# Pool engine's residual add reads the staged copy of x; staging ring primed before the loop, with its waits and counts renumbered

A Trainium2 kernel in raw Bass, reviewed for correctness before it was run.

## The reference

~~~python
import numpy as np
import jax
import jax.numpy as jnp
def _softmax(x, axis=-1):
    return jax.nn.softmax(x, axis=axis)
def _gelu(x):
    return jax.nn.gelu(x, approximate=True)
def _silu(x):
    return jax.nn.silu(x)
def _sigmoid(x):
    return jax.nn.sigmoid(x)
def _layernorm(x, axis=-1, eps=1e-05):
    m = jnp.mean(x, axis=axis, keepdims=True)
    v = jnp.var(x, axis=axis, keepdims=True)
    return (x - m) / jnp.sqrt(v + eps)
def _scatter_add(tgt, idx, src, axis=0):
    return tgt.at[idx].add(src)
def _segment_sum(src, seg, n):
    return jax.ops.segment_sum(src, seg, n)
kernel_name = 'mk_cond_resid_d2_seqx_r4_ab7e6a'
def setup_inputs(seed: int=0):
    np.random.seed(seed)
    _w = jnp.asarray
    def _rec_inputs():
        import jax
        import jax.numpy as jnp
        _rk = jax.random.key(seed)
        x = -0.000125 + 0.9999 * jax.random.normal(jax.random.fold_in(_rk, 1), (8, 256, 256), jnp.float32)
        _lenS = 256 - jax.random.randint(jax.random.fold_in(_rk, 7), (8,), 0, max(1, 256 // 4) + 1, jnp.int32)
        _lenS2 = 256 - jax.random.randint(jax.random.fold_in(_rk, 8), (8,), 0, max(1, 256 // 4) + 1, jnp.int32)
        cond_1024 = -0.00493535 + 1.00056 * jax.random.normal(jax.random.fold_in(_rk, 11), (8, 256), jnp.float32)
        return (x, cond_1024)
    x, cond_1024 = _rec_inputs()
    def _L0_cond_setup():
        import jax, jax.numpy as jnp
        import numpy as np
        N, T, D, H = (64, 128, 256, 256)
        key = jax.random.key(seed)
        k1, k2, k3, k4 = jax.random.split(key, 4)
        x = jax.random.normal(k1, (N, T, D), dtype=jnp.float32)
        h0 = jax.random.normal(k2, (N, H), dtype=jnp.float32)
        Wx = jax.random.normal(k3, (D, H), dtype=jnp.float32) / np.sqrt(D)
        Wh = jax.random.normal(k4, (H, H), dtype=jnp.float32) / np.sqrt(H)
        b = jnp.zeros((H,), dtype=jnp.float32)
        return {'x': x, 'h0': h0, 'Wx': Wx, 'Wh': Wh, 'b': b}
    _L0_cond_all = _L0_cond_setup()
    _L0_cond_in = {k: v for k, v in _L0_cond_all.items() if k in ('Wx', 'Wh', 'b')}
    del _L0_cond_all
    def _L1_cond_setup():
        import jax, jax.numpy as jnp
        import numpy as np
        import math
        D = 256
        H = 256
        key = jax.random.key(seed)
        k1, k2, k3, k4 = jax.random.split(key, 4)
        x = jax.random.normal(k1, (64, 128, D), dtype=jnp.float32)
        h0 = jax.random.normal(k2, (64, H), dtype=jnp.float32)
        Wx = jax.random.normal(k3, (D, 4 * H), dtype=jnp.float32) / math.sqrt(D)
        Wh = jax.random.normal(k4, (H, 4 * H), dtype=jnp.float32) / math.sqrt(H)
        b = jnp.zeros((4 * H,), dtype=jnp.float32)
        return {'x': x, 'h0': h0, 'Wx': Wx, 'Wh': Wh, 'b': b}
    _L1_cond_all = _L1_cond_setup()
    _L1_cond_in = {k: v for k, v in _L1_cond_all.items() if k in ('Wx', 'Wh', 'b')}
    del _L1_cond_all
    return {'x': x, 'cond_1024': cond_1024, 'L0_cond_Wx': _L0_cond_in['Wx'], 'L0_cond_Wh': _L0_cond_in['Wh'], 'L0_cond_b': _L0_cond_in['b'], 'L1_cond_Wx': _L1_cond_in['Wx'], 'L1_cond_Wh': _L1_cond_in['Wh'], 'L1_cond_b': _L1_cond_in['b']}
def reference(x, cond_1024, L0_cond_Wx, L0_cond_Wh, L0_cond_b, L1_cond_Wx, L1_cond_Wh, L1_cond_b):
    import jax
    import jax.numpy as jnp
    def _L0_cond_ref(x, h0, Wx, Wh, b):
        import jax, jax.numpy as jnp
        import numpy as np
        N, T, D, H = (64, 128, 256, 256)
        xW = jnp.einsum('ntd,dh->nth', x, Wx) + b
        xW_t = jnp.swapaxes(xW, 0, 1)
        def step(prev_h, xw):
            next_h = jnp.tanh(prev_h @ Wh + xw)
            return (next_h, next_h)
        _, h_t = jax.lax.scan(step, h0, xW_t)
        return jnp.swapaxes(h_t, 0, 1)
    def _L1_cond_ref(x, h0, Wx, Wh, b):
        import jax, jax.numpy as jnp
        import numpy as np
        import math
        D = 256
        H = 256
        xz = jnp.einsum('ntd,dk->ntk', x, Wx) + b
        c0 = jnp.zeros_like(h0)
        def step(carry, xz_t):
            prev_h, prev_c = carry
            z = xz_t + prev_h @ Wh
            ai, af, ao, ag = jnp.split(z, 4, axis=1)
            i = jax.nn.sigmoid(ai)
            f = jax.nn.sigmoid(af)
            o = jax.nn.sigmoid(ao)
            g = jnp.tanh(ag)
            next_c = f * prev_c + i * g
            next_h = o * jnp.tanh(next_c)
            return ((next_h, next_c), next_h)
        _, hs = jax.lax.scan(step, (h0, c0), jnp.swapaxes(xz, 0, 1))
        return jnp.swapaxes(hs, 0, 1)
    x = x + _L0_cond_ref(x, cond_1024, L0_cond_Wx, L0_cond_Wh, L0_cond_b)
    x = x + _L1_cond_ref(x, cond_1024, L1_cond_Wx, L1_cond_Wh, L1_cond_b)
    return x
_drawn_inputs = setup_inputs
def setup_inputs(seed=0):
    import zlib
    import numpy as np
    out = dict(_drawn_inputs(seed))
    spreads = {'L0_cond_b': (0.0, 0.1), 'L1_cond_b': (0.0, 0.285)}
    factors = {}
    for name, (base, spread) in spreads.items():
        noise = np.random.default_rng([zlib.crc32(name.encode()), seed]).standard_normal(out[name].shape)
        drawn = base * np.exp(spread * noise) if base else spread * noise
        out[name] = jnp.asarray(drawn.astype(out[name].dtype))
    for name, factor in factors.items():
        out[name] = (out[name] * factor).astype(out[name].dtype)
    return out
~~~

## The kernel before

This version passed the check below.

~~~python
import concourse.bass as bass
from concourse import mybir
from contextlib import ExitStack
BATCH, T, D = 8, 256, 256
GATES = 4
TILES, LANES = 4, 32
HALVES = D // (TILES * LANES)
F = HALVES * LANES
PHASES = LANES // BATCH
GROUPS = T // PHASES
BLOCKS = GATES * HALVES
RING = 2
STEPS = RING * PHASES
LEAD = 2
LOOP_GROUPS = GROUPS - 2 * RING
def two_layer_program(nc, x, cond, rnn_wx_d, rnn_wh_d, rnn_b_d, lstm_wx_d, lstm_wh_d, lstm_b_d, out):
    fp32 = mybir.dt.float32
    ALU = mybir.AluOpType
    TANH = mybir.ActivationFunctionType.Tanh
    COPY = mybir.ActivationFunctionType.Copy
    ctx = ExitStack()
    with ctx:
        def sbuf(name, shape):
            return ctx.enter_context(nc.sbuf_tensor(name, shape, fp32))
        def sem(name):
            return ctx.enter_context(nc.semaphore(name))
        rnn_wx = sbuf("rnn_wx", [128, HALVES, TILES, F])
        rnn_wh = sbuf("rnn_wh", [128, HALVES, TILES, F])
        lstm_wx = sbuf("lstm_wx", [128, HALVES, TILES, GATES * F])
        lstm_wh = sbuf("lstm_wh", [128, HALVES, TILES, GATES * F])
        rnn_b = sbuf("rnn_b", [128, TILES, F])
        lstm_b = sbuf("lstm_b", [128, TILES, GATES * F])
        ones = sbuf("ones", [128, LANES])
        x_down = sbuf("x_down", [128, GROUPS, HALVES, LANES])
        cond_down = sbuf("cond_down", [128, HALVES, BATCH])
        x_in = sbuf("x_in", [128, RING, HALVES, LANES])
        x1_in = sbuf("x1_in", [128, RING, HALVES, LANES])
        rnn_h = sbuf("rnn_h", [128, STEPS, HALVES, LANES])
        lstm_h = sbuf("lstm_h", [128, PHASES, HALVES, LANES])
        rnn_z = sbuf("rnn_z", [128, HALVES, LANES])
        lstm_z = sbuf("lstm_z", [128, BLOCKS, LANES])
        gates = sbuf("gates", [128, BLOCKS + HALVES, BATCH])
        terms = sbuf("terms", [128, 2 * HALVES, BATCH])
        tanh_c = sbuf("tanh_c", [128, HALVES, BATCH])
        y_down = sbuf("y_down", [128, RING, HALVES, LANES])
        rnn_acc = [ctx.enter_context(nc.psum_tensor(f"rnn_acc{r}", [128, 512], fp32)) for r in range(RING)]
        lstm_acc = [ctx.enter_context(nc.psum_tensor(f"lstm_acc{r}", [128, 512], fp32)) for r in range(RING)]
        x_loaded = sem("x_loaded")
        x_rest_loaded = sem("x_rest_loaded")
        cond_loaded = sem("cond_loaded")
        rnn_wx_loaded = sem("rnn_wx_loaded")
        rnn_wh_loaded = sem("rnn_wh_loaded")
        lstm_wx_loaded = sem("lstm_wx_loaded")
        lstm_wh_loaded = sem("lstm_wh_loaded")
        rnn_b_loaded = sem("rnn_b_loaded")
        lstm_b_loaded = sem("lstm_b_loaded")
        stored = [sem(f"stored{r}") for r in range(RING)]
        bias_zeroed = sem("bias_zeroed")
        ones_ready = sem("ones_ready")
        rnn_h_zeroed = sem("rnn_h_zeroed")
        lstm_h_zeroed = sem("lstm_h_zeroed")
        lstm_b_scaled = sem("lstm_b_scaled")
        lstm_wx_scaled = sem("lstm_wx_scaled")
        lstm_wh_scaled = sem("lstm_wh_scaled")
        rnn_z_ready = sem("rnn_z_ready")
        rnn_z_turned = sem("rnn_z_turned")
        rnn_h_ready = sem("rnn_h_ready")
        x1_ready = sem("x1_ready")
        lstm_z_ready = sem("lstm_z_ready")
        lstm_z_turned = sem("lstm_z_turned")
        gates_ready = sem("gates_ready")
        terms_ready = sem("terms_ready")
        c_ready = sem("c_ready")
        tanh_c_ready = sem("tanh_c_ready")
        lstm_h_ready = sem("lstm_h_ready")
        y_ready = sem("y_ready")
        x_in_ready = sem("x_in_ready")
        FIRST_X = RING + 1
        def cols(p):
            return slice(BATCH * (p % PHASES), BATCH * (p % PHASES + 1))
        block = ctx.enter_context(nc.Block())
        @block.sync
        def _(sp):
            sp.dma_start(x_down[:, 0:FIRST_X], x[:, 0:FIRST_X]).then_inc(x_loaded, 16)
            sp.dma_start(rnn_wx[:], rnn_wx_d).then_inc(rnn_wx_loaded, 16)
            sp.dma_start(rnn_wh[:], rnn_wh_d).then_inc(rnn_wh_loaded, 16)
            sp.wait_ge(bias_zeroed, 2)
            sp.dma_start(rnn_b[0:1], rnn_b_d).then_inc(rnn_b_loaded, 16)
            sp.dma_start(lstm_b[0:1], lstm_b_d).then_inc(lstm_b_loaded, 16)
            sp.dma_start(x_down[:, FIRST_X:GROUPS], x[:, FIRST_X:GROUPS]).then_inc(x_rest_loaded, 16)
            def store(g, r):
                sp.wait_ge(y_ready, g * PHASES + PHASES)
                sp.dma_start(out[:, bass.ds(g, 1)], y_down[:, r:r + 1]).then_inc(stored[r], 16)
            with sp.Fori(0, GROUPS // RING) as n:
                for r in range(RING):
                    store(n * RING + r, r)
            for r in range(RING):
                sp.wait_ge(stored[r], 16 * GROUPS // RING)
        @block.gpsimd
        def _(pool):
            nc.gpsimd.memset(rnn_b[:], 0.0).then_inc(bias_zeroed, 1)
            nc.gpsimd.memset(lstm_b[:], 0.0).then_inc(bias_zeroed, 1)
            def add_x1(g, r, p, slot):
                nc.gpsimd.tensor_tensor(x1_in[:, r, :, cols(p)],
                                        x_down[:, bass.ds(g, 1), :, cols(p)].rearrange("q o k c -> q (o k) c"),
                                        rnn_h[:, slot, :, cols(p + 1)], ALU.add).then_inc(x1_ready, 1)
            def copy_x(g, r):
                nc.gpsimd.tensor_copy(x_in[:, r], x_down[:, bass.ds(g, 1)].rearrange("q o k c -> q (o k) c")) \
                    .then_inc(x_in_ready, 1)
            def period(g, r, rnn=True, next_x=True):
                for p in range(PHASES):
                    if rnn:
                        pool.wait_ge(rnn_h_ready, (g + LEAD) * PHASES + p + 2)
                        pool.wait_ge(y_ready, g * PHASES + p + 1)
                        add_x1(g + LEAD, r, p, (PHASES * r + p + 1) % STEPS)
                    if next_x and p == 0:
                        copy_x(g + LEAD + 1, (r + LEAD + 1) % RING)
            pool.wait_ge(x_loaded, 16)
            for g in range(LEAD):
                for p in range(PHASES):
                    pool.wait_ge(rnn_h_ready, g * PHASES + p + 2)
                    add_x1(g, g, p, (PHASES * g + p + 1) % STEPS)
            pool.wait_ge(x_rest_loaded, 16)
            with pool.Fori(0, LOOP_GROUPS // RING) as n:
                for r in range(RING):
                    period(n * RING + r, r)
            for g in range(LOOP_GROUPS, GROUPS - LEAD):
                period(g, g % RING, next_x=g + LEAD + 1 < GROUPS)
        @block.scalar
        def _(act):
            act.dma_start(cond_down[:], cond).then_inc(cond_loaded, 16)
            act.dma_start(lstm_wx[:], lstm_wx_d).then_inc(lstm_wx_loaded, 16)
            act.dma_start(lstm_wh[:], lstm_wh_d).then_inc(lstm_wh_loaded, 16)
            act.wait_ge(cond_loaded, 16)
            act.wait_ge(rnn_h_zeroed, 1)
            nc.scalar.activation(rnn_h[:, 0, :, cols(0)], cond_down[:], COPY).then_inc(rnn_h_ready, 1)
            def rnn_tanh(s, r, p):
                slot = (PHASES * r + p + 1) % STEPS
                act.wait_ge(rnn_z_turned, s + 1)
                nc.scalar.activation(rnn_h[:, slot, :, cols(p + 1)], rnn_z[:, :, cols(p)], TANH) \
                    .then_inc(rnn_h_ready, 1)
            def period(g, r, rnn=True):
                for p in range(PHASES):
                    t = g * PHASES + p
                    act.wait_ge(lstm_z_turned, t + 1)
                    nc.scalar.activation(gates[:, 0:BLOCKS], lstm_z[:, :, cols(p)], TANH).then_inc(gates_ready, 1)
                    act.wait_ge(c_ready, t + 2)
                    nc.scalar.activation(tanh_c[:], gates[:, BLOCKS:], TANH, scale=0.5).then_inc(tanh_c_ready, 1)
                    if rnn:
                        rnn_tanh((g + LEAD) * PHASES + p, r, p)
            for s in range(STEPS):
                rnn_tanh(s, s // PHASES, s % PHASES)
            with act.Fori(0, LOOP_GROUPS // RING) as n:
                for r in range(RING):
                    period(n * RING + r, r)
            for g in range(LOOP_GROUPS, GROUPS):
                period(g, g % RING, rnn=g + LEAD < GROUPS)
        @block.vector
        def _(dve):
            nc.vector.memset(rnn_h[:], 0.0).then_inc(rnn_h_zeroed, 1)
            nc.vector.memset(ones[:], 0.0).then_inc(ones_ready, 1)
            dve.wait_ge(ones_ready, 1)
            nc.vector.memset(ones[0:1], 1.0).then_inc(ones_ready, 1)
            nc.vector.memset(lstm_h[:], 0.0).then_inc(lstm_h_zeroed, 1)
            nc.vector.memset(gates[:, BLOCKS:], 0.0).then_inc(c_ready, 1)
            dve.wait_ge(cond_loaded, 16)
            dve.wait_ge(lstm_h_zeroed, 1)
            nc.vector.tensor_scalar(lstm_h[:, 0, :, cols(0)], cond_down[:], 2.0, None, ALU.mult).then_inc(lstm_h_ready, 1)
            def rnn_turn(s, r):
                dve.wait_ge(rnn_z_ready, s + 1)
                nc.vector.transpose(rnn_z[:].rearrange("q k c -> q (k c)"), rnn_acc[r][:, 0:F]).then_inc(rnn_z_turned, 1)
            def scale(w, sigmoid, tanh, signal):
                view = w.rearrange("q (j n) -> q j n", j=TILES)
                nc.vector.tensor_scalar(view[:, :, 0:3 * F], view[:, :, 0:3 * F], sigmoid, None, ALU.mult) \
                    .then_inc(signal, 1)
                if tanh != 1.0:
                    nc.vector.tensor_scalar(view[:, :, 3 * F:], view[:, :, 3 * F:], tanh, None, ALU.mult) \
                        .then_inc(signal, 1)
            def period(n, g, r, rnn=True):
                for p in range(PHASES):
                    t = g * PHASES + p
                    dve.wait_ge(lstm_z_ready, t + 1)
                    nc.vector.transpose(lstm_z[:].rearrange("q k c -> q (k c)"), lstm_acc[r][:, 0:GATES * F]) \
                        .then_inc(lstm_z_turned, 1)
                    dve.wait_ge(gates_ready, t + 1)
                    nc.vector.scalar_tensor_tensor(out=terms[:], in0=gates[:, 0:2 * HALVES], scalar=1.0,
                                                   in1=gates[:, 3 * HALVES:5 * HALVES],
                                                   op0=ALU.add, op1=ALU.mult).then_inc(terms_ready, 1)
                    dve.wait_ge(terms_ready, t + 1)
                    nc.vector.scalar_tensor_tensor(out=gates[:, BLOCKS:], in0=terms[:, HALVES:], scalar=0.5,
                                                   in1=terms[:, 0:HALVES],
                                                   op0=ALU.mult, op1=ALU.add).then_inc(c_ready, 1)
                    dve.wait_ge(tanh_c_ready, t + 1)
                    h = lstm_h[:, (p + 1) % PHASES, :, cols(p + 1)]
                    nc.vector.scalar_tensor_tensor(out=h, in0=gates[:, 2 * HALVES:3 * HALVES], scalar=1.0,
                                                   in1=tanh_c[:], op0=ALU.add, op1=ALU.mult).then_inc(lstm_h_ready, 1)
                    if p == 0:
                        dve.wait_ge(stored[r], n * 16)
                    dve.wait_ge(lstm_h_ready, t + 2)
                    dve.wait_ge(x1_ready, t + 1)
                    nc.vector.scalar_tensor_tensor(out=y_down[:, r, :, cols(p)], in0=h, scalar=0.5,
                                                   in1=x1_in[:, r, :, cols(p)],
                                                   op0=ALU.mult, op1=ALU.add).then_inc(y_ready, 1)
                    if rnn:
                        rnn_turn((g + LEAD) * PHASES + p, r)
            for s in range(STEPS):
                rnn_turn(s, s // PHASES)
                if s == 0:
                    dve.wait_ge(lstm_wx_loaded, 16)
                    for k in range(HALVES):
                        scale(lstm_wx[:, k].rearrange("q j n -> q (j n)"), 0.5, 1.0, lstm_wx_scaled)
                if s == 1:
                    dve.wait_ge(lstm_b_loaded, 16)
                    scale(lstm_b[:].rearrange("q j n -> q (j n)"), 0.5, 1.0, lstm_b_scaled)
                if s == 2:
                    dve.wait_ge(lstm_wh_loaded, 16)
                    for k in range(HALVES):
                        scale(lstm_wh[:, k].rearrange("q j n -> q (j n)"), 0.25, 0.5, lstm_wh_scaled)
            with dve.Fori(0, LOOP_GROUPS // RING) as n:
                for r in range(RING):
                    period(n, n * RING + r, r)
            for g in range(LOOP_GROUPS, GROUPS):
                period(g // RING, g, g % RING, rnn=g + LEAD < GROUPS)
        @block.tensor
        def _(pe):
            def add_product(acc, stationary, moving, start=False):
                m, n = stationary.shape[-1], moving.shape[-1]
                for j in range(TILES):
                    last = nc.tensor.matmul(acc[LANES * j:LANES * j + m, 0:n], stationary, moving[:, j],
                                            start=start, stop=True, skip_group_check=True,
                                            tile_position=(0, LANES * j))
                return last
            def rnn_input(g, r, stationary):
                add_product(rnn_acc[r], ones[:], rnn_b[:], start=True)
                for k in range(HALVES):
                    add_product(rnn_acc[r], stationary[:, k], rnn_wx[:, k])
            def rnn_step(s, r, p):
                slot, m = PHASES * r + p, BATCH * (p + 1)
                pe.wait_ge(rnn_h_ready, s + 1)
                for k in range(HALVES):
                    last = add_product(rnn_acc[r], rnn_h[:, slot, k, 0:m], rnn_wh[:, k])
                last.then_inc(rnn_z_ready, 1)
            def lstm_input(piece, r):
                if piece == 0:
                    add_product(lstm_acc[r], ones[:], lstm_b[:], start=True)
                else:
                    add_product(lstm_acc[r], x1_in[:, r, piece - 1], lstm_wx[:, piece - 1])
            def lstm_step(t, r, p):
                m = BATCH * (p + 1)
                pe.wait_ge(lstm_h_ready, t + 1)
                for k in range(HALVES):
                    last = add_product(lstm_acc[r], lstm_h[:, p, k, 0:m], lstm_wh[:, k])
                last.then_inc(lstm_z_ready, 1)
            def period(g, r, rnn=True, next_rnn=True, next_lstm=True):
                nxt = (r + 1) % RING
                for p in range(PHASES):
                    lstm_step(g * PHASES + p, r, p)
                    if rnn:
                        rnn_step((g + LEAD) * PHASES + p, r, p)
                    if next_lstm and p <= HALVES:
                        if p == 1:
                            pe.wait_ge(x1_ready, (g + 2) * PHASES)
                        lstm_input(p, nxt)
                    if next_rnn and p == PHASES - 1:
                        pe.wait_ge(x_in_ready, g + 1)
                        rnn_input(g + LEAD + 1, nxt, x_in[:, nxt])
            pe.wait_ge(ones_ready, 2)
            pe.wait_ge(rnn_b_loaded, 16)
            pe.wait_ge(x_loaded, 16)
            pe.wait_ge(rnn_wx_loaded, 16)
            rnn_input(0, 0, x_down[:, 0])
            pe.wait_ge(rnn_wh_loaded, 16)
            for s in range(STEPS):
                rnn_step(s, s // PHASES, s % PHASES)
                if s == 0:
                    rnn_input(1, 1, x_down[:, 1])
                if s == PHASES:
                    rnn_input(2, 0, x_down[:, 2])
                    pe.wait_ge(lstm_b_scaled, 1)
                    lstm_input(0, 0)
                    pe.wait_ge(lstm_wx_scaled, HALVES)
                if s == PHASES + 1:
                    pe.wait_ge(x1_ready, PHASES)
                    lstm_input(1, 0)
                    lstm_input(2, 0)
            pe.wait_ge(lstm_wh_scaled, 2 * HALVES)
            with pe.Fori(0, LOOP_GROUPS // RING) as n:
                for r in range(RING):
                    period(n * RING + r, r)
            for g in range(LOOP_GROUPS, GROUPS):
                period(g, g % RING, rnn=g + LEAD < GROUPS, next_rnn=g + LEAD + 1 < GROUPS,
                       next_lstm=g + 1 < GROUPS)
def kernel(x, cond_1024, L0_cond_Wx, L0_cond_Wh, L0_cond_b, L1_cond_Wx, L1_cond_Wh, L1_cond_b):
    import numpy as np
    import concourse.bacc as bacc
    from concourse.bass_utils import run_bass_kernel_spmd
    def down(a, lead):
        return a.reshape(TILES, HALVES, LANES, *a.shape[1:]).swapaxes(1, 2).reshape(TILES * LANES, HALVES, *a.shape[1:])
    def by_tile(w):
        lead = w.shape[:-1]
        return np.moveaxis(w.reshape(*lead, -1, TILES, F), -2, -3).reshape(*lead, TILES, -1)
    def weights(w):
        return by_tile(down(np.asarray(w), 0))
    xt = np.asarray(x).reshape(BATCH, GROUPS, PHASES, D).transpose(3, 1, 2, 0).reshape(D, GROUPS, LANES)
    arrays = {
        "x": down(xt, 0).transpose(0, 2, 1, 3),
        "cond": down(np.asarray(cond_1024).T, 0),
        "rnn_wx": weights(L0_cond_Wx), "rnn_wh": weights(L0_cond_Wh),
        "rnn_b": by_tile(np.asarray(L0_cond_b)[None]),
        "lstm_wx": weights(L1_cond_Wx), "lstm_wh": weights(L1_cond_Wh),
        "lstm_b": by_tile(np.asarray(L1_cond_b)[None]),
    }
    arrays = {f"{name}_dram": np.ascontiguousarray(a) for name, a in arrays.items()}
    nc = bacc.Bacc("TRN2", target_bir_lowering=False, num_devices=1)
    args = [nc.dram_tensor(name, a.shape, mybir.dt.from_np(a.dtype), kind="ExternalInput").ap()
            for name, a in arrays.items()]
    out = nc.dram_tensor("y_dram", (TILES * LANES, GROUPS, HALVES, LANES), mybir.dt.float32, kind="ExternalOutput").ap()
    two_layer_program(nc, *args, out)
    got = run_bass_kernel_spmd(nc, [arrays], core_ids=[0]).results[0]["y_dram"]
    got = got.reshape(TILES, LANES, GROUPS, HALVES, PHASES, BATCH).transpose(5, 2, 4, 0, 3, 1)
    return np.ascontiguousarray(got.reshape(BATCH, T, D))
~~~

## The change

Inside the loop, Pool's residual add for layer one reads the static staging buffer `x_in` instead of addressing `x_down` at a run-time group, so only the staging copy still needs a dynamic address. Group `LEAD` is staged once before the loop, so that every later group is found in its ring slot. Pool gets two waits on its own semaphores at the head of each period, one for the staged data and one for the slot's reuse, and TensorE's count moves up by one for the extra copy. Literal group numbers are replaced by `LEAD`.

~~~diff
--- before.py
+++ after.py
@@ -74,9 +74,9 @@
         tanh_c_ready = sem("tanh_c_ready")
         lstm_h_ready = sem("lstm_h_ready")
         y_ready = sem("y_ready")
         x_in_ready = sem("x_in_ready")
-        FIRST_X = RING + 1
+        FIRST_X = LEAD + 1
         def cols(p):
             return slice(BATCH * (p % PHASES), BATCH * (p % PHASES + 1))
         block = ctx.enter_context(nc.Block())
         @block.sync
@@ -99,28 +99,32 @@
         @block.gpsimd
         def _(pool):
             nc.gpsimd.memset(rnn_b[:], 0.0).then_inc(bias_zeroed, 1)
             nc.gpsimd.memset(lstm_b[:], 0.0).then_inc(bias_zeroed, 1)
-            def add_x1(g, r, p, slot):
-                nc.gpsimd.tensor_tensor(x1_in[:, r, :, cols(p)],
-                                        x_down[:, bass.ds(g, 1), :, cols(p)].rearrange("q o k c -> q (o k) c"),
-                                        rnn_h[:, slot, :, cols(p + 1)], ALU.add).then_inc(x1_ready, 1)
+            def add_x1(x_group, r, p):
+                nc.gpsimd.tensor_tensor(x1_in[:, r, :, cols(p)], x_group[:, :, cols(p)],
+                                        rnn_h[:, (PHASES * r + p + 1) % STEPS, :, cols(p + 1)],
+                                        ALU.add).then_inc(x1_ready, 1)
             def copy_x(g, r):
                 nc.gpsimd.tensor_copy(x_in[:, r], x_down[:, bass.ds(g, 1)].rearrange("q o k c -> q (o k) c")) \
                     .then_inc(x_in_ready, 1)
             def period(g, r, rnn=True, next_x=True):
                 for p in range(PHASES):
                     if rnn:
+                        if p == 0:
+                            pool.wait_ge(x_in_ready, g + 1)
+                            pool.wait_ge(x1_ready, (g + LEAD) * PHASES)
                         pool.wait_ge(rnn_h_ready, (g + LEAD) * PHASES + p + 2)
                         pool.wait_ge(y_ready, g * PHASES + p + 1)
-                        add_x1(g + LEAD, r, p, (PHASES * r + p + 1) % STEPS)
+                        add_x1(x_in[:, r], r, p)
                     if next_x and p == 0:
                         copy_x(g + LEAD + 1, (r + LEAD + 1) % RING)
             pool.wait_ge(x_loaded, 16)
             for g in range(LEAD):
                 for p in range(PHASES):
                     pool.wait_ge(rnn_h_ready, g * PHASES + p + 2)
-                    add_x1(g, g, p, (PHASES * g + p + 1) % STEPS)
+                    add_x1(x_down[:, g], g, p)
+            copy_x(LEAD, 0)
             pool.wait_ge(x_rest_loaded, 16)
             with pool.Fori(0, LOOP_GROUPS // RING) as n:
                 for r in range(RING):
                     period(n * RING + r, r)
@@ -261,9 +265,9 @@
                         if p == 1:
                             pe.wait_ge(x1_ready, (g + 2) * PHASES)
                         lstm_input(p, nxt)
                     if next_rnn and p == PHASES - 1:
-                        pe.wait_ge(x_in_ready, g + 1)
+                        pe.wait_ge(x_in_ready, g + 2)
                         rnn_input(g + LEAD + 1, nxt, x_in[:, nxt])
             pe.wait_ge(ones_ready, 2)
             pe.wait_ge(rnn_b_loaded, 16)
             pe.wait_ge(x_loaded, 16)
@@ -274,9 +278,9 @@
                 rnn_step(s, s // PHASES, s % PHASES)
                 if s == 0:
                     rnn_input(1, 1, x_down[:, 1])
                 if s == PHASES:
-                    rnn_input(2, 0, x_down[:, 2])
+                    rnn_input(LEAD, 0, x_down[:, LEAD])
                     pe.wait_ge(lstm_b_scaled, 1)
                     lstm_input(0, 0)
                     pe.wait_ge(lstm_wx_scaled, HALVES)
                 if s == PHASES + 1:
~~~

## The check

The check is the build for the chip, then a run in the instruction-level simulator with its race detector on. The run must end, and the outputs must be finite and agree with the reference within bounds. The ways it can end:

A. it passes
B. a data race: two accesses to the same memory (SBUF, PSUM or DRAM) that nothing orders, a PSUM bank conflict among them
C. a semaphore race: a wait that different increments can meet, or an increment or clear that is not ordered with a wait and can change what the wait sees
D. deadlock or hang: instructions wait on each other for ever, whether the build finds the cycle, the simulator stops, or the run times out
E. NaN or inf turns up in an output or on the way
F. wrong values: finite, but they differ from the reference by more than the check allows
G. a read of memory that was never written or still holds another tile's data, or an access out of bounds
H. the build refuses the kernel: no space, an operand or instruction that the hardware rules do not allow, or a check of the builder such as low-precision accumulation
I. the chip stops the program with an error

## The review, before the run

Constants: PHASES 4, GROUPS 64, RING 2, STEPS 8, LEAD 2, LOOP_GROUPS 60, HALVES 2.

**Which group sits in which slot.** `copy_x(LEAD, 0)` puts group 2 in slot 0. Period g copies group g+3 into slot (g+1)%2, and its adds need group g+2 in slot g%2. Period 0 finds group 2 in slot 0, period 1 finds group 3 in slot 1, and period 2 finds group 4 in slot 0. This holds through period 61, which needs group 63 in slot 1, copied in period 60.

**`x_in_ready` counts.** The prologue gives 1, and period g's copy brings it to g+2. Pool's `pool.wait_ge(x_in_ready, g + 1)` therefore covers exactly the copy of group g+2. TensorE's `pe.wait_ge(x_in_ready, g + 2)` covers group g+3, which it then reads from `x_in[:, nxt]`. Copies run for g = 0..60, so the final value is 62. Pool at g=61 needs 62, and TensorE's last wait at g=60 needs 62. Both are met.

**Read after write on Pool.** The add and the copy run on one engine, where issue order alone should not be relied on. The new `x_in_ready` wait orders the staged read after its copy.

**Write after read in `x_in`, the place that deserves the least trust.** The copy in period g overwrites slot (g+1)%2, which the four adds of period g-1 have just read. `pool.wait_ge(x1_ready, (g + LEAD) * PHASES)` asks for 8 + 4g. The adds before period g number 8 in the prologue plus 4 per period, exactly 8 + 4g, so all reads are finished. The adds at p=1..3 of period g read slot g%2, while that period's copy writes the other slot.

**TensorE's read of the overwritten slot.** Group g+1 was read by `rnn_input` at the end of TensorE's period g-2. Pool's copy follows `rnn_h_ready >= (g+2)*4 + 2`. That value needs recurrent step (g+2)*4, which TensorE issues after that read. The order runs through `rnn_z_ready`, `rnn_z_turned` and `rnn_h_ready`. Group 2 in slot 0 has no TensorE reader, because TensorE takes `x_down[:, LEAD]`.

**`x_down`.** FIRST_X is still 3. The early `copy_x(LEAD, 0)` reads group 2, which the first DMA wrote, and comes after `x_loaded`. The second DMA writes groups 3..63, which are disjoint, and every in-loop copy follows `x_rest_loaded`.

**`x1_in`.** The overwrite still waits for `y_ready >= 4g + p + 1`. That result depends on the LSTM step TensorE issued after it read the group, so both VectorE's and TensorE's reads are finished.

**`rnn_h`.** The slot formula `(PHASES * r + p + 1) % STEPS` equals the argument formerly passed. ScalarE overwrites the slot eight steps later, behind `rnn_z_turned`. VectorE signals that after its `x1_ready` wait, so Pool's read comes first.

**Deadlock.** Pool's new waits name only increments from its own earlier instructions. The prologue adds need `rnn_h_ready` up to 9, which the cond copy plus eight prologue tanhs supply. TensorE's prologue does not wait for `x_in_ready`. The period-0 copy follows the same waits as before, so no new cycle appears.

**Semaphore races.** Each of the two semaphores has one incrementing engine, is never cleared, and only rises.

**Shapes and build.** `x_in[:, r]` and `x_down[:, g]` are both [128, 2, 32]. Slicing by `cols(p)` gives [128, 2, 8], matching the output and the `rnn_h` operand. All operands are fp32 in SBUF. `bass.ds` with a Python integer was already used in the tail, and the loop now carries fewer dynamic addresses.

**Uninitialised reads and numerics.** Each copy fills its whole slot before any read. The same fp32 values are added, so results do not change.

Chances: A 93%, B 3%, C 1%, D 1%, E 0.3%, F 0.7%, G 0.3%, H 0.6%, I 0.1%.

Forecast: A

## The result

The version passed the check.

## An earlier try

An earlier version of this change failed with a data race:

~~~text
RaceCondition: Single-core race (core 0)
READ(x_in) without proper synchronization with prior op WRITE(x_in) which is Pool instruction #16, but this READ is only synchronized with Pool instructions through #11.
Prior Instruction I-113 :  PL TensorCopy out=[dt.float32@x_in_set:[[128, 128], [1, 64]]] in=[dt.float32@x_down_set+128:[[4096, 128], [1, 64]]]  update:S[x_in_ready]++1
Current Instruction I-134 :  PL TensorTensor wait:S[y_ready]>=R[Pool_tmp_131] out=[dt.float32@x1_in_set:[[128, 128], [32, 2], [1, 8]]] in=[dt.float32@x_in_set:[[128, 128], [32, 2], [1, 8]], dt.float32@rnn_h_set+72:[[512, 128], [32, 2], [1, 8]]] op=AluOpType.add  update:S[x1_ready]++1
~~~

From that version to this one:

~~~diff
--- before.py
+++ after.py
@@ -110,6 +110,9 @@
             def period(g, r, rnn=True, next_x=True):
                 for p in range(PHASES):
                     if rnn:
+                        if p == 0:
+                            pool.wait_ge(x_in_ready, g + 1)
+                            pool.wait_ge(x1_ready, (g + LEAD) * PHASES)
                         pool.wait_ge(rnn_h_ready, (g + LEAD) * PHASES + p + 2)
                         pool.wait_ge(y_ready, g * PHASES + p + 1)
                         add_x1(x_in[:, r], r, p)
~~~

## Which parts matter

Each of these was run through the same check:

- the change without its part at lines 265 to 265 (from `pe.wait_ge(x_in_ready, g + 1)`) of the kernel before: failed with a data race ("RaceCondition: Single-core race (core 0) / READ(x_in) without proper synchronization with prior op WRITE(x_in) which is Pool instruction #18, but this READ is only synchronized with Pool instructions through #16. / Prior Instruction I-139 :  PL TensorCopy out=[dt.float32@x_in_set+64:[[128, 128], [1, 64]]] in=[dt.float32@x_down_set:R[Pool_tmp_146][[4096, 128], [1, 64]]]  update:S[x_in_ready]++1")

## Why

The riskiest place is Pool reading, with one instruction, what it wrote with another. `copy_x` fills `x_in`, and `add_x1(x_in[:, r], r, p)` now reads it on the same engine.

The earlier try decides this. It had the same copy and add without the two waits at `p == 0`, and it failed with a data race. Its writer read `x_down_set+128`. A group is 64 elements per partition, so this is group 2, the copy before the loop. Its reader used slot 0 of `x_in` and `rnn_h_set+72`, which is slot 1 plus 8 columns: the `r = 0`, `p = 0` add in the loop. By the message that reader was ordered only through Pool #11, and the copy was #16.

Now `pool.wait_ge(x_in_ready, g + 1)` stands before that add. Copies issued before period g number 1 + g, so the wait names exactly the copies that must be finished, the one of group g+2 last.

TensorE's count is the second place. The prologue copy raises `x_in_ready` once, and period g's copy of group g+3 raises it to g+2. `pe.wait_ge(x_in_ready, g + 2)` matches that. With the old `g + 1`, the prologue copy alone meets the wait at g = 0. The run with that line restored failed with a race against a copy into `x_in_set+64`, slot 1, where group 3 goes in period 0. Its printed text does not show the reading instruction. TensorE's `rnn_input(g + LEAD + 1, nxt, x_in[:, nxt])` is the one whose wait was weakened.

A slip the other way would hang (not run). If TensorE waited for `g + 3` at the end of period 0, it would need Pool's period 1 copy. In code order TensorE's wait comes first and `lstm_step` for t = 4 after it. Pool's copy waits for `y_ready` 5, which needs that step.

The third place is slot reuse. Period g's copy overwrites slot (g+1)%2, read by period g-1's adds. `pool.wait_ge(x1_ready, (g + LEAD) * PHASES)` asks for 4g+8, and 8 prologue adds plus 4 per period give exactly that. The other waits reach less far: TensorE's `x1_ready` wait in period g-1 asks for 4g+4, and VectorE's at t = 4g asks for 4g+1. Period g-1's adds raise the count from 4g+4 to 4g+8, and the copy that the `x_in_ready` wait names comes after only the first of them, so by this trace nothing else covers the other three. No run removes this wait alone.

TensorE's reads of the same slot end in time as well. It read group g+1 at the end of its period g-2. Pool's copy follows `rnn_h_ready` of 4(g+2)+2, which needs a recurrent step that TensorE issues in period g.

The counts also end well. Copies total 62, Pool's last wait asks for 62 at g = 61, and TensorE's asks for 62 at g = 60. Group 2 is in the first load because `FIRST_X = LEAD + 1` is 3.

The evidence does not settle whether the `x1_ready` wait is needed by itself, because the earlier try lacked both waits and the printed message names only one race. That the `x_in_ready` wait cures that particular race rests on the counts and on the final pass.

## On a chip

The simulator demands a semaphore between Pool's copy and Pool's add, but whether a chip would go wrong without it is not shown: the Trainium skill's GPSIMD Engine Reference describes stale reads where one core reads partitions that a different core wrote, while here both instructions cover the same 128 partitions. With the waits in place that page has a write complete only once its data has landed in SBUF, so nothing shown suggests a new chip hazard from this change. No run on a chip is shown.

## The review in hindsight

The forecast was right. The deciding step was counting copies instead of trusting Pool's issue order: "The add and the copy run on one engine, where issue order alone should not be relied on." The earlier try confirms this, since the same code without the waits raced at exactly that read. The count for TensorE, which the review says "covers group g+3", is borne out by the run with the old wait, which raced, and by the pass.

The review put its least trust in the overwrite of a slot by the next copy. The runs instead showed the two read-after-write places failing when their protection was missing or too weak, while the overwrite was never tested by itself. That is a matter of emphasis: the arithmetic it gave there, 8 + 4g against 8 + 4g, holds.

## What to carry to other kernels

When an instruction starts to read a buffer that its own engine produces, give it a semaphore wait on the producing instruction; the earlier try shows that the race detector does not accept Pool's program order for a copy followed by a read. When a prologue adds one more increment to a shared semaphore, recheck the count in every wait on it: one wait left a step behind was a race here. Where one engine makes the increments in order, derive each wait value as the number of increments up to and including the one whose result is needed, and check it at the first and last trip.
